# A change to a kernel

A Trainium2 kernel in raw Bass. Each change is traced through the code before it is run; then its result is given, and at the end why.

## The inputs

The reference program's inputs, by name, type and shape:

~~~text
L0_attn_x: float32 [4, 256, 256]
L0_attn_norm1_w: float32 [256]
L0_attn_left_W: float32 [256, 256]
L0_attn_left_b: float32 [256]
L0_attn_right_W: float32 [256, 256]
L0_attn_right_b: float32 [256]
L0_attn_conv_w: float32 [4, 256]
L0_attn_conv_b: float32 [256]
L0_attn_ga_W: float32 [256, 256]
L0_attn_ga_b: float32 [256]
L0_attn_gx_W: float32 [256, 256]
L0_attn_gx_b: float32 [256]
L0_attn_a_param: float32 [256]
L0_attn_out_W: float32 [256, 256]
L0_attn_out_b: float32 [256]
L0_attn_norm2_w: float32 [256]
L0_attn_up1_W: float32 [256, 768]
L0_attn_up1_b: float32 [768]
L0_attn_up2_W: float32 [256, 768]
L0_attn_up2_b: float32 [768]
L0_attn_down_W: float32 [768, 256]
L0_attn_down_b: float32 [256]
L0_ffn_gate_w: float32 [256, 8]
L0_ffn_w1: float32 [8, 256, 1024]
L0_ffn_b1: float32 [8, 1024]
L0_ffn_w2: float32 [8, 1024, 256]
L0_ffn_b2: float32 [8, 256]
L0_c: float32 [4, 256]
L0_wmod: float32 [256, 1536]
~~~

## The kernel

This version passes the check below. Parts that the changes do not touch are left out, as marked.

~~~python
from contextlib import ExitStack
import concourse.bass as bass
from concourse import mybir
ALU = mybir.AluOpType
ACT = mybir.ActivationFunctionType
F32 = mybir.dt.float32
F32R = mybir.dt.float32r
I32 = mybir.dt.int32
P = 128
HT = 512
CAP = 320
class Order:
    def __init__(self):
        self.filled, self.drained, self.at, self.next = [0] * 8, [0] * 8, {}, 0
    def take(self, key, drains=1, bank=None):
        b = self.next if bank is None else bank
        self.next = (b + 1) % 8
        self.filled[b] += 1
        self.at[key] = (b, self.filled[b], self.drained[b])
        self.drained[b] += drains
    def loop(self, key, bank):
        self.at[key] = (bank, self.filled[bank], self.drained[bank])
class Steps:
    def __init__(self, engine, sem):
        self.engine, self.sem, self.n = engine, sem, 0
    def mark(self, ins):
        ins.then_inc(self.sem, 1)
        self.n += 1
        return self.n
    def need(self, n):
        self.engine.wait_ge(self.sem, n)
    def link(self, ins):
        self.need(self.mark(ins))
def adaln_block(nc, I, out):
    B, S, D = I["L0_attn_x"].shape
    H = I["L0_attn_left_W"].shape[1]
    F = I["L0_attn_up1_W"].shape[1]
    _, E = I["L0_ffn_gate_w"].shape
    FE = I["L0_ffn_w1"].shape[2]
    T = B * S
    NH = T // HT
    TT = T // P
    TH = HT // P
    BH = HT // S
    KD, KH, KF, KE = D // P, H // P, F // P, FE // P
    TAPS = I["L0_attn_conv_w"].shape[0]
    PAD = TAPS - 1
    assert KD == 2 and KH == KD and KF == 6 and NH == 2 and BH == 2 and E == 8 and KE == 8
    EPACK = KD * FE
    assert KE * D == EPACK
# ... lines 51 to 105 left out
    with ctx:
        sem = lambda n: ctx.enter_context(nc.semaphore(n))
        bank = [ctx.enter_context(nc.psum_tensor(f"bank{b}", [P, HT], F32)) for b in range(8)]
# ... lines 109 to 111 left out
        def at(name, off, shape, dt=F32):
            return nc.alloc_sbuf_tensor_at(name, [P, *shape], dt, offset=off)
        def region(size):
            off = top[0]
            top[0] += (size + 31) // 32 * 32
            return off
        def new(name, shape, dt=F32):
            n = 4
            for s in shape:
                n *= s
            return at(name, region(n), shape, dt)
# ... lines 123 to 141 left out
        before = new("before", [E, E])
# ... lines 143 to 153 left out
        hT = new("hT", [KD, T])
        o_n = top[0]
        n_hi = new("n_hi", [KD, T], F32R)
        n_lo = new("n_lo", [KD, T], F32R)
        EB = EPACK * 4
        first = [("right", H), ("left", H), ("ga", H), ("gx", H), ("out", D)]
        NA = len(first) * KD * D
        o_wa = top[0]
        wa_hi, wa_lo = new("wa_hi", [len(first), KD, D], F32R), new("wa_lo", [len(first), KD, D], F32R)
        NM = KD * F
        second = ["up1", "up2", "down"]
        o_wm = top[0]
        wm_hi, wm_lo = new("wm_hi", [3, NM], F32R), new("wm_lo", [3, NM], F32R)
        o_raw = region(3 * NM * 4)
        raw_a = at("raw_a", o_raw, [len(first), KD, D])
        raw_m = at("raw_m", o_raw, [3, NM])
        o_x = region(TT * D * 4)
        x_tok, x2_tok = at("x_tok", o_x, [TT, D]), at("x2_tok", o_x, [TT, D])
        o_r1 = region(2 * KF * T * 4)
        TB = KD * T * 4
        u = at("u", o_r1, [KH, T])
        square = at("square", o_r1, [KD, T])
        xn = at("xn", o_r1 + TB, [KD, T])
        gel = at("gel", o_r1 + TB, [KH, T])
        u_hi, u_lo = at("u_hi", o_r1 + 2 * TB, [KH, T], F32R), at("u_lo", o_r1 + 3 * TB, [KH, T], F32R)
        y_hi, y_lo = at("y_hi", o_r1 + 4 * TB, [KH, T], F32R), at("y_lo", o_r1 + 5 * TB, [KH, T], F32R)
        v_hi, v_lo = at("v_hi", o_r1, [KF, T], F32R), at("v_lo", o_r1 + 3 * TB, [KF, T], F32R)
        HB = HT * 4
        o_t = region(12 * HB)
        tmp = at("tmp", o_t, [12, HT])
        wmod = at("wmod", o_t, [KD, 6 * D])
        xhat = at("xhat", o_t + 6 * HB, [TT, D])
        o_rbuf = top[0]
        rbuf = new("rbuf", [4, BH, S + PAD])
        e_raw1 = at("e_raw1", o_raw, [EPACK])
        e_raw2 = at("e_raw2", o_raw + EB, [EPACK])
        assert 4 * EB <= 6 * NM * 4 and 2 * EB <= 3 * NM * 4
        e1_hi, e1_lo = at("e1_hi", o_wm, [KD, FE], F32R), at("e1_lo", o_wm + EB, [KD, FE], F32R)
        e2_hi, e2_lo = at("e2_hi", o_wm + 2 * EB, [KE, D], F32R), at("e2_lo", o_wm + 3 * EB, [KE, D], F32R)
        cwT = at("cwT", o_r1 + 3 * TB, [T])
        xhat2 = at("xhat2", o_t, [TT, D])
        g_hi = at("g_hi", o_r1, [KE, T], F32R)
        g_lo = at("g_lo", o_r1 + KE * T * 4, [KE, T], F32R)
        g_raw = at("g_raw", o_r1 + 2 * KE * T * 4, [4, HT])
        acc = at("acc", o_xT, [TT, D])
        assert 2 * KE * T * 4 + 4 * HB <= 2 * KF * T * 4 + 12 * HB
        w1_hi, w1_lo, w2_hi, w2_lo = [], [], [], []
        for s, o in enumerate((o_wa, o_wm)):
            w1_hi.append(at(f"w1_hi{s}", o, [KD, FE], F32R))
            w1_lo.append(at(f"w1_lo{s}", o + EB, [KD, FE], F32R))
        for s, o in enumerate((o_wm + 2 * EB, o_n)):
            w2_hi.append(at(f"w2_hi{s}", o, [KE, D], F32R))
            w2_lo.append(at(f"w2_lo{s}", o + EB, [KE, D], F32R))
        assert 2 * EB <= 2 * NA * 4 and 4 * EB <= 6 * NM * 4 and 2 * EB <= 2 * TB
        h2_tok = at("h2_tok", o_r1, [TT, D])
        y_a, y_b = at("y_a", o_r1 + TB, [TT, D]), at("y_b", o_r1 + 2 * TB, [TT, D])
        CB4 = CAP * 4
        own_hi = at("own_hi", o_r1 + 3 * TB, [KE, CAP], F32R)
        own_lo = at("own_lo", o_r1 + 3 * TB + KE * CB4, [KE, CAP], F32R)
        assert 3 * TB + 2 * KE * CB4 <= 2 * KF * T * 4
        ST = (CAP + P - 1) // P
        LAST = CAP - (ST - 1) * P
        own_raw = at("own_raw", o_t, [4, CAP])
        o_c = o_t + 4 * CB4
        xe_hi = [at(f"xe_hi{s}", o_c + 2 * s * CB4, [KD, CAP], F32R) for s in range(2)]
        xe_lo = [at(f"xe_lo{s}", o_c + (4 + 2 * s) * CB4, [KD, CAP], F32R) for s in range(2)]
        xe_tok = [at(f"xe_tok{s}", o_c + 8 * CB4 + s * ST * D * 4, [ST, D]) for s in range(2)]
        assert 12 * CB4 + 2 * ST * D * 4 <= 12 * HB and 2 * ST * D * 4 <= 4 * BH * (S + PAD) * 4
        y_tok = [at(f"y_tok{s}", o_rbuf + s * ST * D * 4, [ST, D]) for s in range(2)]
        assert top[0] <= nc.sbuf_usable_end, (top[0], nc.sbuf_usable_end)
        ones = small[:, 0:1]
        eps_ln, eps_rms = small[:, 1:2], small[:, 2:3]
        def C(name, k=0):
            return cols[:, row[name] + k:row[name] + k + 1]
        def M(which, dt, b):
            return mod[:, 2 * which + dt, b:b + 1]
        SA, CA, GA, SB, CB, GB = range(6)
        x_view = I["L0_attn_x"].rearrange("b s d -> (b s) d").rearrange("(t p) d -> p t d", p=P)
        out_view = out.rearrange("b s d -> (b s) d").rearrange("(t p) d -> p t d", p=P)
        def packed(w):
            return w.rearrange("(k p) n -> p k n", p=P)
        x_in = [sem(f"x_in{h}") for h in range(NH)]
        vec_in, c_in, wmod_in, ffn_in = sem("vec_in"), sem("c_in"), sem("wmod_in"), sem("ffn_in")
        a_in = [sem(f"a_in_{n}") for n, _ in first]
        m_in = [sem(f"m_in_{n}") for n in second]
        wa_hi_done, wa_lo_done, wm_hi_done, wm_lo_done = (sem(n) for n in ("wa_hi_done", "wa_lo_done", "wm_hi_done", "wm_lo_done"))
        ident_done, consts_done = sem("ident_done"), sem("consts_done")
        silu_done, cT_done, mod_done = sem("silu_done"), sem("cT_done"), sem("mod_done")
        cols_done, gbb_done, lru_done, b1c_done = sem("cols_done"), sem("gbb_done"), sem("lru_done"), sem("b1c_done")
        mv_done, std_done, xhat_done = sem("mv_done"), sem("std_done"), sem("xhat_done")
# ... lines 244 to 262 left out
        own_done, own_hi_done, own_lo_done = sem("own_done"), sem("own_hi_done"), sem("own_lo_done")
        y_made = sem("y_made")
        y_out = [sem(f"y_out{s}") for s in range(2)]
        a_gathered = [sem(f"a_gathered{t}") for t in range(TT)]
        b_gathered = [sem(f"b_gathered{t}") for t in range(TT)]
        w1_hi_done, w1_lo_done, w2_hi_done, w2_lo_done = sem("w1_hi_done"), sem("w1_lo_done"), sem("w2_hi_done"), sem("w2_lo_done")
        raw1_in, raw2_in = sem("raw1_in"), sem("raw2_in")
        e1_hi_done, e1_lo_done = sem("e1_hi_done"), sem("e1_lo_done")
        e2_hi_done, e2_lo_done = sem("e2_hi_done"), sem("e2_lo_done")
# ... lines 272 to 279 left out
        def three(m, n):
            return ((m[0], n[0]), (m[0], n[1]), (m[1], n[0]))
        x_rows = nc.dram_tensor("x_rows", (E * CAP, D), F32, kind="Internal").ap()
        y_rows = nc.dram_tensor("y_rows", (E * CAP, D), F32, kind="Internal").ap()
        whole = (ST - 1) * P
        fills = (E * CAP + T - 1) // T
        def overflowed(engine):
            engine.wait_ge(overflow_done, 1)
            return engine.value_load(overflow[0:1, 0:1], min_val=0, max_val=1)
        block = ctx.enter_context(nc.Block())
        @block.sync
        def _(sp):
# ... lines 292 to 295 left out
                    sp.dma_start(wmod[:, :, 0:2 * D], packed(I["L0_wmod"])[:, :, 0:2 * D]).then_inc(wmod_in, 16)
            def load_a(n):
                sp.dma_start(raw_a[:, n], packed(I["L0_attn_" + first[n][0] + "_W"])).then_inc(a_in[n], 16)
            def load_m(n):
                sp.dma_start(raw_m[:, n].rearrange("p (k n) -> p k n", k=KF if second[n] == "down" else KD),
                             packed(I["L0_attn_" + second[n] + "_W"])).then_inc(m_in[n], 16)
            for n in range(4):
                load_a(n)
            sp.dma_start(wmod[:, :, 2 * D:], packed(I["L0_wmod"])[:, :, 2 * D:]).then_inc(wmod_in, 16)
            load_a(4)
            load_m(2)
            sp.wait_ge(wa_hi_done, len(first))
            sp.wait_ge(wa_lo_done, len(first))
            load_m(0)
            load_m(1)
            sp.wait_ge(wm_hi_done, 3)
            sp.wait_ge(wm_lo_done, 3)
            w1v = I["L0_ffn_w1"].rearrange("e (k p) n -> p e k n", p=P)
            w2v = I["L0_ffn_w2"].rearrange("e (k p) n -> p e k n", p=P)
            def load_w1(e):
                sp.dma_start(e_raw1[:].rearrange("p (e k n) -> p e k n", e=1, k=KD), w1v[:, bass.ds(e, 1)]).then_inc(raw1_in, 16)
            def load_w2(e):
                sp.dma_start(e_raw2[:].rearrange("p (e k n) -> p e k n", e=1, k=KE), w2v[:, bass.ds(e, 1)]).then_inc(raw2_in, 16)
            load_w1(0)
            load_w2(0)
            xr = I["L0_attn_x"].rearrange("b s d -> (b s) d")
            for first_row in range(0, E * CAP, T):
                n = min(T, E * CAP - first_row)
                sp.dma_start(x_rows[first_row:first_row + n], xr[0:n]).then_inc(rows_filled, 16)
            sp.wait_ge(rows_filled, 16 * fills)
            ov = overflowed(sp)
            with sp.If(ov == 0):
                def rows_of(buf, e):
                    r = buf.rearrange("(e c) d -> e c d", c=CAP)[bass.ds(e, 1)]
                    return (r[:, 0:whole].rearrange("e (k p) d -> p (e k) d", p=P), r[:, whole:].rearrange("e c d -> c e d"))
                def load_x(e, s):
                    a, b = rows_of(x_rows, e)
                    sp.dma_start(xe_tok[s][:, 0:ST - 1, :], a).then_inc(xe_in[s], 16)
                    sp.dma_start(xe_tok[s][0:LAST, ST - 1:ST, :], b).then_inc(xe_in[s], 16)
                def expert(i, s, last):
                    kept = (lambda v: v) if isinstance(i, int) else sp.snap
                    _, f5, _ = order.at[("rest", 1)]
                    e = kept(i * 2 + s)
                    behind, turned = kept(i * 2 + s + 1), kept(i * 2 + (s + f5))
                    if not last:
                        if s == 0:
                            sp.wait_ge(b_scattered, 16 * TT)
                        sp.wait_ge(filled[5], turned)
                        load_x(behind, 1 - s)
                        sp.wait_ge(w1_lo_done, behind)
                        load_w1(behind)
                        sp.wait_ge(w2_lo_done, behind)
                        load_w2(behind)
                    a, b = rows_of(y_rows, e)
                    sp.wait_ge(y_made, behind)
                    sp.dma_start(a, y_tok[s][:, 0:ST - 1, :]).then_inc(y_out[s], 16)
                    sp.dma_start(b, y_tok[s][0:LAST, ST - 1:ST, :]).then_inc(y_out[s], 16)
                sp.wait_ge(a_scattered, 16 * TT)
                load_x(0, 0)
                with sp.Fori(0, E // 2 - 1) as i:
                    expert(i, 0, False)
                    expert(i, 1, False)
                expert(E // 2 - 1, 0, False)
                expert(E // 2 - 1, 1, True)
                for p in range(TT // 2):
                    sp.wait_ge(acc_done, 2 * (p + 1))
                    sp.dma_start(out_view[:, 2 * p:2 * p + 2, :], y_b[:, 2 * p:2 * p + 2, :]).then_inc(stored, 16)
                sp.wait_ge(stored, 16 * (TT // 2))
            with sp.Else():
                sp.wait_ge(w1_lo_done, 1)
                sp.wait_ge(w2_lo_done, 1)
                load_w1(0)
                load_w2(0)
                with sp.Fori(1, E) as e:
                    sp.wait_ge(e1_hi_done, e)
                    sp.wait_ge(e1_lo_done, e)
                    load_w1(e)
                    sp.wait_ge(e2_hi_done, e)
                    sp.wait_ge(e2_lo_done, e)
                    load_w2(e)
                for hf in range(NH):
                    sp.wait_ge(acc_done, (hf + 1) * TH)
                    sp.dma_start(out_view[:, hf * TH:(hf + 1) * TH, :], acc[:, hf * TH:(hf + 1) * TH, :]).then_inc(stored, 16)
                sp.wait_ge(stored, 16 * NH)
        @block.tensor
        def _(pe):
            def begin(key):
                b, _, need = order.at[key]
                if need:
                    pe.wait_ge(drained[b], need)
                return b, bank[b]
            def end(ins, b):
                ins.then_inc(filled[b], 1)
            def until_drained(key, times=1):
                b, _, before_ = order.at[key]
                pe.wait_ge(drained[b], before_ + times)
            def transposes(key, src, n, rows_, step=P):
                b, ps = begin(key)
                for j in range(n):
                    ins = nc.tensor.transpose(ps[:, j * step:j * step + rows_], src(j), ident[0:rows_, 0:rows_])
                end(ins, b)
            def product(key, w, x, k, n=HT):
                b, ps = begin(key)
                for c in range(k):
                    for t, (l, r) in enumerate(three(w(c), x(c))):
                        ins = nc.tensor.matmul(ps[:, 0:n], l, r, start=(c == 0 and t == 0), stop=(c == k - 1 and t == 2))
                end(ins, b)
                return ins
            def mean_square(key, hf):
                b, ps = begin(key)
                for j in range(TH):
                    for dt in range(KD):
                        ins = nc.tensor.matmul(ps[:, j:j + 1], square[:, dt, hf * HT + j * P:hf * HT + (j + 1) * P], ones,
                                               start=(dt == 0), stop=(dt == KD - 1))
                end(ins, b)
            def spread(key, hf):
                b, ps = begin(key)
                for j in range(TH):
                    ins = nc.tensor.matmul(ps[:, j * P:(j + 1) * P], rinv[:, hf, j:j + 1].to_broadcast([P, P]), ident[:],
                                           start=True, stop=True)
                end(ins, b)
            hs = [slice(h * HT, (h + 1) * HT) for h in range(NH)]
# ... lines 418 to 430 left out
            def x_blocks(key, hf, src):
                for dt in range(KD):
                    transposes((key, hf, dt), lambda j: src[:, hf * TH + j, dt * P:(dt + 1) * P], TH, P)
# ... lines 434 to 453 left out
            def wa(n):
                return lambda m: lambda c: (wa_hi[:, n, c, m * P:(m + 1) * P], wa_lo[:, n, c, m * P:(m + 1) * P])
            def wm(n, k):
                w = [x[:, n].rearrange("p (k n) -> p k n", k=k) for x in (wm_hi, wm_lo)]
                return lambda m: lambda c: tuple(x[:, c, m * P:(m + 1) * P] for x in w)
            def split_of(hi, lo, hf):
                return lambda c: (hi[:, c, hs[hf]], lo[:, c, hs[hf]])
            def wa_ready(n):
                pe.wait_ge(wa_hi_done, n + 1)
                pe.wait_ge(wa_lo_done, n + 1)
            def wm_ready(n):
                pe.wait_ge(wm_hi_done, n)
                pe.wait_ge(wm_lo_done, n)
# ... lines 467 to 541 left out
            b, ps = begin("places")
            nc.tensor.matmul(ps[:, 0:TT * E], earlier[:], sel.rearrange("p t e -> p (t e)"), start=True, stop=False)
            nc.tensor.matmul(ps[:, TT * E:(TT + 1) * E], all_ones[:], sel[:, 0, :], start=False, stop=False)
            for t in range(TT):
                first_t = max(t + 1, 1)
                n = TT - first_t + (1 if t > 0 else 0)
                if n:
                    ins = nc.tensor.matmul(ps[:, first_t * E:(first_t + n) * E].rearrange("p (t e) -> p t e", e=E), all_ones[:],
                                           sel[:, t:t + 1, :].to_broadcast([P, n, E]), start=False, stop=(t == TT - 1))
            end(ins, b)
            pe.wait_ge(top_done, 1)
# ... lines 553 to 559 left out
            for p in range(TT // 2):
                b, ps = begin(("b2", p))
                for q in range(2):
                    t = 2 * p + q
                    ins = nc.tensor.matmul(ps[:, q * D:(q + 1) * D], cwT[0:E, t * P:(t + 1) * P], b2_row[0:E, :], start=True, stop=True)
                end(ins, b)
            def all_experts():
                pe.wait_ge(h2_hi, NH * KD)
                pe.wait_ge(h2_lo, NH * KD)
                with pe.Fori(0, E) as e:
                    pe.wait_ge(e1_hi_done, e + 1)
                    pe.wait_ge(e1_lo_done, e + 1)
                    for n in range(NH * KE):
                        hf, f = n // KE, n % KE
                        b, _, need = order.at[("s1", n % 4)]
                        pe.wait_ge(drained[b], e * (NH * KE // 4) + need + n // 4)
                        for c in range(KD):
                            for t, (l, r) in enumerate(three([x[:, c, f * P:(f + 1) * P] for x in (e1_hi, e1_lo)], split_of(n_hi, n_lo, hf)(c))):
                                ins = nc.tensor.matmul(bank[b][:], l, r, start=(c == 0 and t == 0), stop=(c == KD - 1 and t == 2))
                        end(ins, b)
                    pe.wait_ge(e2_hi_done, e + 1)
                    pe.wait_ge(e2_lo_done, e + 1)
                    for t8 in range(TT):
                        hf = t8 // TH
                        if t8 % TH == 0:
                            pe.wait_ge(eg_hi_done, e * NH * KE + (hf + 1) * KE)
                            pe.wait_ge(eg_lo_done, e * NH * KE + (hf + 1) * KE)
                        b, _, need = order.at[("rest", t8 % 4)]
                        pe.wait_ge(drained[b], e * (TT // 4) + need + t8 // 4)
                        ts_ = slice(t8 * P, (t8 + 1) * P)
                        for c in range(KE):
                            for t, (l, r) in enumerate(three((g_hi[:, c, ts_], g_lo[:, c, ts_]), (e2_hi[:, c, :], e2_lo[:, c, :]))):
                                ins = nc.tensor.matmul(bank[b][:, 0:D], l, r, start=(c == 0 and t == 0), stop=(c == KE - 1 and t == 2))
                        end(ins, b)
            slot_tiles = [(k, P) for k in range(ST - 1)] + [(ST - 1, LAST)]
            def turn(s):
                for dt in range(KD):
                    for k, n in slot_tiles:
                        ins = nc.tensor.transpose(bank[4 + dt][:, k * P:k * P + n], xe_tok[s][0:n, k, dt * P:(dt + 1) * P], ident[0:n, 0:n])
                    end(ins, 4 + dt)
            def expert(i, s, last):
                e = i * 2 + s
                pe.wait_ge(w1_hi_done, e + 1)
                pe.wait_ge(w1_lo_done, e + 1)
                pe.wait_ge(xe_hi_done, e * KD + KD)
                pe.wait_ge(xe_lo_done, e * KD + KD)
                for f in range(KE):
                    b, _, need = order.at[("s1", f % 4)]
                    pe.wait_ge(drained[b], e * (KE // 4) + need + f // 4)
                    for c in range(KD):
                        for t, (l, r) in enumerate(three([w[s][:, c, f * P:(f + 1) * P] for w in (w1_hi, w1_lo)], (xe_hi[s][:, c, :], xe_lo[s][:, c, :]))):
                            ins = nc.tensor.matmul(bank[b][:, 0:CAP], l, r, start=(c == 0 and t == 0), stop=(c == KD - 1 and t == 2))
                    end(ins, b)
                if not last:
                    pe.wait_ge(xe_in[1 - s], i * 32 + (32 if s == 0 else 64))
                    turn(1 - s)
                pe.wait_ge(w2_hi_done, e + 1)
                pe.wait_ge(w2_lo_done, e + 1)
                for k, n in slot_tiles:
                    b, _, need = order.at[("rest", 2 + k % 2)]
                    per = 1 if k % 2 else 2
                    pe.wait_ge(drained[b], e * per + need + k // 2)
                    for c in range(KE):
                        if k == 0:
                            pe.wait_ge(own_lo_done, e * KE + c + 1)
                        for t, (l, r) in enumerate(three([g[:, c, k * P:k * P + n] for g in (own_hi, own_lo)], (w2_hi[s][:, c, :], w2_lo[s][:, c, :]))):
                            ins = nc.tensor.matmul(bank[b][0:n, 0:D], l, r, start=(c == 0 and t == 0), stop=(c == KE - 1 and t == 2))
                    end(ins, b)
            ov = overflowed(pe)
            with pe.If(ov == 0):
# ... lines 630 to 634 left out
                with pe.Fori(0, E // 2 - 1) as i:
                    expert(i, 0, False)
                    expert(i, 1, False)
                expert(E // 2 - 1, 0, False)
                expert(E // 2 - 1, 1, True)
            with pe.Else():
                all_experts()
        @block.scalar
        def _(act):
            def full(key):
                b, n, _ = order.at[key]
                act.wait_ge(filled[b], n)
                return b, bank[b]
            def until_drained(key, times=1):
                b, _, before_ = order.at[key]
                act.wait_ge(drained[b], before_ + times)
            hs = [slice(h * HT, (h + 1) * HT) for h in range(NH)]
            for n, (name, k) in enumerate(names):
                v = I["L0_attn_" + name]
                v = v.rearrange("(k p) -> k p", p=P) if name != "conv_w" else v.rearrange("t (k p) -> (t k) p", p=P)
# ... lines 655 to 660 left out
            def a_hi(n):
                act.wait_ge(a_in[n], 16)
                nc.scalar.activation(wa_hi[:, n], raw_a[:, n], ACT.Copy).then_inc(wa_hi_done, 1)
            def m_hi(n):
                act.wait_ge(m_in[n], 16)
                nc.scalar.activation(wm_hi[:, n], raw_m[:, n], ACT.Copy).then_inc(wm_hi_done, 1)
            def ln_root(n):
                hf = (n - 1) % NH
                act.wait_ge(mv_done, n)
                nc.scalar.activation(std[:, hf * TH:(hf + 1) * TH], mv[:, hf * TH:(hf + 1) * TH, 1], ACT.Sqrt,
                                     bias=eps_ln).then_inc(std_done, 1)
            def squares(hf, key, times):
                for dt in range(KD):
                    until_drained((key, hf, dt), times)
                    nc.scalar.activation(square[:, dt, hs[hf]], hT[:, dt, hs[hf]], ACT.Square).then_inc(square_done, 1)
            def mean_root(key, hf):
                b, ps = full(key)
                nc.scalar.activation(rms[:, hf, :], ps[:, 0:TH], ACT.Sqrt, bias=eps_rms, scale=1.0 / D).then_inc(drained[b], 1)
            def hi_of_n(hf, key):
                for dt in range(KD):
                    until_drained(key, dt + 1)
                    nc.scalar.activation(n_hi[:, dt, hs[hf]], xn[:, dt, hs[hf]], ACT.Copy).then_inc(n_hi_done, 1)
            act.wait_ge(consts_done, 2)
            ln_root(1)
# ... lines 685 to 694 left out
            def right(hf, m):
                n = hf * KH + m
                b, ps = full(("right", hf, m))
                nc.scalar.activation(rbuf[:, n, :, PAD:], ps[:].rearrange("p (b s) -> p b s", b=BH), ACT.Identity,
                                     bias=C("right_b", m)).then_inc(drained[b], 1)
                nc.scalar.activation(u[:, m, hs[hf]], ps[:], ACT.Identity, bias=lru[:, 7, m:m + 1],
                                     scale=C("conv_w", PAD * KH + m)).then_inc(drained[b], 1)
            def u_hi_of(n):
                hf, m = n // KH, n % KH
                act.wait_ge(conv_done, n + 1)
                nc.scalar.activation(u_hi[:, m, hs[hf]], u[:, m, hs[hf]], ACT.Copy).then_inc(u_hi_done, 1)
            right(0, 0)
            right(0, 1)
# ... lines 708 to 723 left out
            for hf in range(NH):
                for dt in range(KD):
                    b, ps = full(("xr", hf, dt))
                    nc.scalar.activation(xT[:, dt, hs[hf]], ps[:], ACT.Copy).then_inc(drained[b], 1)
            m_hi(2)
            full(("gb", 1))
            for hf in range(NH):
                for m in range(KH):
                    for g, bias in enumerate(("ga_b", "gx_b")):
                        b, ps = full(("gate", hf, m, g))
                        nc.scalar.activation(tmp[:, 4 * g + hf * KH + m, :], ps[:], ACT.Sigmoid, bias=C(bias, m)).then_inc(drained[b], 1)
            act.wait_ge(lru_done, 2)
            for k in range(4):
                m = k % KH
                until_drained(("gate", k // KH, m, 0))
                nc.scalar.activation(tmp[:, 8 + k, :], tmp[:, k, :], ACT.Exp, scale=lru[:, 5, m:m + 1]).then_inc(lru_out, 1)
                act.wait_ge(lru_out, 2 * k + 1)
                nc.scalar.activation(tmp[:, k, :], tmp[:, k, :], ACT.Tanh, scale=lru[:, 6, m:m + 1]).then_inc(lru_out, 1)
            for k in range(4):
                act.wait_ge(lru_out, 2 * k + 2)
                nc.scalar.activation(tmp[:, k, :], tmp[:, k, :], ACT.Sqrt).then_inc(root_out, 1)
            m_hi(0)
            m_hi(1)
            for n in range(NH * KH):
                act.wait_ge(y_done, n + 1)
                nc.scalar.activation(y_hi[:, n % KH, hs[n // KH]], u[:, n % KH, hs[n // KH]], ACT.Copy).then_inc(y_hi_done, 1)
            for hf in range(NH):
                squares(hf, "out", 1)
                mean_root(("ms2", hf), hf)
            for hf in range(NH):
                hi_of_n(hf, ("rb2", hf))
            def v_hi_of(n):
                until_drained(("up2", n // KF, n % KF))
                nc.scalar.activation(v_hi[:, n % KF, hs[n // KF]], tmp[:, 4 + n % 4, :], ACT.Copy).then_inc(v_hi_done, 1)
            for n in range(NH * KF):
                b, ps = full(("up1", n // KF, n % KF))
                if n >= 4:
                    until_drained(("up2", (n - 4) // KF, (n - 4) % KF))
                nc.scalar.activation(tmp[:, n % 4, :], ps[:], ACT.Gelu, bias=C("up1_b", n % KF)).then_inc(drained[b], 1)
                if n >= 1:
                    v_hi_of(n - 1)
            v_hi_of(NH * KF - 1)
            act.wait_ge(raw1_in, 16)
            nc.scalar.activation(w1_hi[0][:], e_raw1[:].rearrange("p (k n) -> p k n", k=KD), ACT.Copy).then_inc(w1_hi_done, 1)
            ln_root(3)
            ln_root(4)
            for hf in range(NH):
                for p in range(2):
                    until_drained(("x2t", hf, p))
                    b, ps = full(("x2t", hf, p))
                    nc.scalar.activation(x2_tok[:, hf * TH + 2 * p:hf * TH + 2 * p + 2, :], ps[:].rearrange("p (q d) -> p q d", q=2),
                                         ACT.Copy).then_inc(drained[b], 1)
            until_drained("logits", 2)
            nc.scalar.activation(rt[:, 1, :, :], rt[:, 0, :, :], ACT.Exp).then_inc(exp_done, 1)
            for p in range(TT // 2):
                b, ps = full(("h2t", p))
                nc.scalar.activation(h2_tok[:, 2 * p:2 * p + 2, :], ps[:].rearrange("p (q d) -> p q d", q=2), ACT.Copy).then_inc(drained[b], 1)
            act.wait_ge(raw2_in, 16)
            nc.scalar.activation(w2_hi[0][:], e_raw2[:].rearrange("p (k n) -> p k n", k=KE), ACT.Copy).then_inc(w2_hi_done, 1)
            def all_experts():
                for hf in range(NH):
                    for dt in range(KD):
                        nc.scalar.activation(n_hi[:, dt, hs[hf]], hT[:, dt, hs[hf]], ACT.Copy).then_inc(h2_hi, 1)
                act.wait_ge(rest_done, TT // 2)
                with act.Fori(0, E) as e:
                    act.wait_ge(raw1_in, e * 16 + 32)
                    nc.scalar.activation(e1_hi[:], e_raw1[:].rearrange("p (k n) -> p k n", k=KD), ACT.Copy).then_inc(e1_hi_done, 1)
                    nc.scalar.activation(b1_now[:], b1c[:, bass.ds(e * KE, KE)], ACT.Copy).then_inc(bias_done, 1)
                    act.wait_ge(bias_done, e + 1)
                    for n in range(NH * KE):
                        hf, f = n // KE, n % KE
                        b, base, before_ = order.at[("s1", n % 4)]
                        act.wait_ge(filled[b], e * (NH * KE // 4) + base + n // 4 + 1)
                        act.wait_ge(g_free, e * NH * KE + n + 1)
                        nc.scalar.activation(g_raw[:, n % 4, :], bank[b][:], ACT.Gelu,
                                             bias=b1_now[:, f:f + 1]).then_inc(drained[b], 1)
                        act.wait_ge(drained[b], e * (NH * KE // 4) + before_ + n // 4 + 1)
                        nc.scalar.activation(g_hi[:, f, hs[hf]], g_raw[:, n % 4, :], ACT.Copy).then_inc(eg_hi_done, 1)
                        if n == 3:
                            act.wait_ge(raw2_in, e * 16 + 32)
                            nc.scalar.activation(e2_hi[:], e_raw2[:].rearrange("p (k n) -> p k n", k=KE), ACT.Copy).then_inc(e2_hi_done, 1)
            def x_hi(e, s):
                for dt in range(KD):
                    b, base, _ = order.at[("rest", dt)]
                    act.wait_ge(filled[b], e + base + 1)
                    nc.scalar.activation(xe_hi[s][:, dt, :], bank[b][:, 0:CAP], ACT.Copy).then_inc(xe_hi_done, 1)
            def expert(i, s, last):
                e = i * 2 + s
                act.wait_ge(bias_done, e + 1)
                for f in range(KE):
                    b, base, _ = order.at[("s1", f % 4)]
                    act.wait_ge(filled[b], e * (KE // 4) + base + f // 4 + 1)
                    if f >= 4:
                        act.wait_ge(own_lo_done, e * KE + f - 3)
                    nc.scalar.activation(own_raw[:, f % 4, :], bank[b][:, 0:CAP], ACT.Gelu, bias=b1_own[:, s, f:f + 1]).then_inc(drained[b], 1)
                    if f == 3 and not last:
                        act.wait_ge(raw1_in, e * 16 + 32)
                        nc.scalar.activation(w1_hi[1 - s][:], e_raw1[:].rearrange("p (k n) -> p k n", k=KD), ACT.Copy).then_inc(w1_hi_done, 1)
                if not last:
                    x_hi(e + 1, 1 - s)
                    act.wait_ge(raw2_in, e * 16 + 32)
                    nc.scalar.activation(w2_hi[1 - s][:], e_raw2[:].rearrange("p (k n) -> p k n", k=KE), ACT.Copy).then_inc(w2_hi_done, 1)
            ov = overflowed(act)
            with act.If(ov == 0):
                x_hi(0, 0)
                with act.Fori(0, E // 2 - 1) as i:
                    expert(i, 0, False)
                    expert(i, 1, False)
                expert(E // 2 - 1, 0, False)
                expert(E // 2 - 1, 1, True)
            with act.Else():
                all_experts()
        @block.vector
        def _(dve):
            st = Steps(dve, dve_step)
            def full(key):
                b, n, _ = order.at[key]
                dve.wait_ge(filled[b], n)
                return b, bank[b]
            def until_drained(key, times=1):
                b, _, before_ = order.at[key]
                dve.wait_ge(drained[b], before_ + times)
            hs = [slice(h * HT, (h + 1) * HT) for h in range(NH)]
            nc.vector.memset(small[:, 0:1], 1.0).then_inc(consts_done, 1)
            nc.vector.memset(small[:, 1:2], 1e-5)
            nc.vector.memset(small[:, 2:3], 1e-8).then_inc(consts_done, 1)
            pads = st.mark(nc.vector.memset(rbuf[:, :, :, 0:PAD], 0.0))
            for e in range(E):
                slot_base_ready = st.mark(nc.vector.memset(slot_base[:, e:e + 1], float(e * CAP + 1)))
            dve.sem_inc(g_free, 4)
            for s in range(2):
                dve.sem_inc(y_out[s], 32)
            def ln_stats(tile):
                for j, src in tile:
                    last = nc.vector.bn_stats(stat[:, j, :], src)
                st.link(last)
                for j, _ in tile:
                    last = nc.vector.bn_aggr(mv[:, j, :], stat[:, j, :])
                last.then_inc(mv_done, 1)
            def ln_apply(tile, dst, n, empties=None):
                hf = (n - 1) % NH
                dve.wait_ge(std_done, n)
                st.link(nc.vector.reciprocal(rstd[:, hf * TH:(hf + 1) * TH], std[:, hf * TH:(hf + 1) * TH]))
                for k, (j, src) in enumerate(tile):
                    last = nc.vector.tensor_scalar(dst[:, j, :], src, mv[:, j, 0:1], rstd[:, j:j + 1], ALU.subtract, ALU.mult)
                    if empties and k % 2 == 1:
                        last.then_inc(drained[empties[k // 2]], 1)
                return last
            def x_tiles(hf):
                return [(j, x_tok[:, j, :]) for j in range(hf * TH, (hf + 1) * TH)]
# ... lines 874 to 889 left out
            def modulate(key, hf, scale, shift):
                for dt in range(KD):
                    b, ps = full((key, hf, dt))
                    for q in range(BH):
                        bb = hf * BH + q
                        nc.vector.tensor_scalar(hT[:, dt, bb * S:(bb + 1) * S], ps[:, q * S:(q + 1) * S],
                                                M(scale, dt, bb), M(shift, dt, bb), ALU.mult, ALU.add).then_inc(drained[b], 1)
            modulate("xh", 0, CA, SA)
            modulate("xh", 1, CA, SA)
            def rms_inverse(key, hf, n):
                until_drained(key)
                nc.vector.reciprocal(rinv[:, hf, :], rms[:, hf, :]).then_inc(rinv_done, 1)
            def rms_apply(key, hf, src, w):
                b, ps = full(key)
                for dt in range(KD):
                    until_drained((src[0], hf, dt), src[1])
                for dt in range(KD):
                    ins = nc.vector.scalar_tensor_tensor(out=xn[:, dt, hs[hf]], in0=hT[:, dt, hs[hf]], scalar=C(w, dt), in1=ps[:],
                                                         op0=ALU.mult, op1=ALU.mult)
                    ins.then_inc(drained[b], 1)
                until_drained(key, 2)
            def rms_lo(key, hf, n):
                b, _, _ = order.at[key]
                for dt in range(KD):
                    dve.wait_ge(n_hi_done, KD * (n - 1) + dt + 1)
                    ins = nc.vector.tensor_tensor(n_lo[:, dt, hs[hf]], xn[:, dt, hs[hf]], n_hi[:, dt, hs[hf]].bitcast(F32), ALU.subtract)
                    ins.then_inc(n_lo_done, 1)
# ... lines 917 to 926 left out
            def bounded(g, s1, s2):
                st.mark(nc.vector.tensor_scalar(s1, g, 0.0, 2.0, ALU.is_ge, ALU.mult))
                st.link(nc.vector.tensor_scalar(s2, g, -1.0, None, ALU.mult))
                st.link(nc.vector.tensor_tensor(s2, s2, g, ALU.max))
                st.link(nc.vector.tensor_scalar(s2, s2, 0.25, None, ALU.max))
                st.link(nc.vector.scalar_tensor_tensor(out=g, in0=s1, scalar=-1.0, in1=s2, op0=ALU.add, op1=ALU.mult))
# ... lines 933 to 942 left out
            def conv(n):
                hf, m = n // KH, n % KH
                until_drained(("right", hf, m), 2)
                for k in range(PAD):
                    ins = nc.vector.scalar_tensor_tensor(
                        out=u[:, m, hs[hf]].rearrange("p (b s) -> p b s", b=BH), in0=rbuf[:, n, :, k:k + S],
                        scalar=C("conv_w", k * KH + m), in1=u[:, m, hs[hf]].rearrange("p (b s) -> p b s", b=BH),
                        op0=ALU.mult, op1=ALU.add)
                    if k < PAD - 1:
                        st.link(ins)
                ins.then_inc(conv_done, 1)
# ... lines 954 to 967 left out
            SERIES = 9
# ... lines 969 to 978 left out
            def u_of(k):
                return u[:, k % KH, hs[k // KH]]
# ... lines 981 to 984 left out
            for k in range(4):
# ... lines 986 to 989 left out
                for q in range(BH):
                    uq = u_of(k)[:, q * S:(q + 1) * S]
                    last = st.mark(nc.vector.tensor_tensor_scan(uq, tmp[:, 8 + k, q * S:(q + 1) * S], uq, 0.0, ALU.mult, ALU.add))
                st.need(last)
                until_drained(("left", k // KH, k % KH))
                nc.vector.tensor_tensor(u_of(k), gel[:, k % KH, hs[k // KH]], u_of(k), ALU.mult).then_inc(y_done, 1)
# ... lines 996 to 1026 left out
            def x2_tiles(hf):
                out_ = []
                for p in range(2):
                    b, ps = full(("x2t", hf, p))
                    out_ += [(hf * TH + 2 * p + q, ps[:, q * D:(q + 1) * D]) for q in range(2)]
                return out_
# ... lines 1033 to 1108 left out
            with dve.If(ov == 0):
                def x_lo(e, s):
                    for dt in range(KD):
                        b, base, _ = order.at[("rest", dt)]
                        dve.wait_ge(xe_hi_done, e * KD + dt + 1)
                        nc.vector.tensor_tensor(xe_lo[s][:, dt, :], bank[b][:, 0:CAP], xe_hi[s][:, dt, :].bitcast(F32), ALU.subtract).then_inc(xe_lo_done, 1)
                def expert(i, s, last):
                    e = i * 2 + s
                    nc.vector.tensor_copy(b1_own[:, s, :], b1c[:, bass.ds(e * KE, KE)]).then_inc(bias_done, 1)
                    for f in range(KE):
                        b, _, before_ = order.at[("s1", f % 4)]
                        dve.wait_ge(drained[b], e * (KE // 4) + before_ + f // 4 + 1)
                        nc.vector.tensor_copy(own_hi[:, f, :], own_raw[:, f % 4, :]).then_inc(own_hi_done, 1)
                        dve.wait_ge(own_hi_done, e * KE + f + 1)
                        nc.vector.tensor_tensor(own_lo[:, f, :], own_raw[:, f % 4, :], own_hi[:, f, :].bitcast(F32), ALU.subtract).then_inc(own_lo_done, 1)
                    if not last:
                        x_lo(e + 1, 1 - s)
                    dve.wait_ge(y_out[s], i * 32 + 32)
                    for k in range(ST):
                        n = P if k < ST - 1 else LAST
                        b, base, _ = order.at[("rest", 2 + k % 2)]
                        dve.wait_ge(filled[b], e * (1 if k % 2 else 2) + base + k // 2 + 1)
                        nc.vector.tensor_copy(y_tok[s][0:n, k, :], bank[b][0:n, 0:D]).then_inc(drained[b], 1)
                    for j, per in ((2, 2), (3, 1)):
                        b, _, before_ = order.at[("rest", j)]
                        dve.wait_ge(drained[b], e * per + before_ + per)
                    dve.sem_inc(y_made, 1)
                x_lo(0, 0)
                with dve.Fori(0, E // 2 - 1) as i:
                    expert(i, 0, False)
                    expert(i, 1, False)
                expert(E // 2 - 1, 0, False)
                expert(E // 2 - 1, 1, True)
                for y, w, gathered in ((y_a, w_a, a_gathered), (y_b, w_b, b_gathered)):
                    for t in range(TT):
# ... lines 1144 to 1146 left out
                        if y is y_a:
                            last = st.mark(nc.vector.tensor_tensor(x2_tok[:, t, :], x2_tok[:, t, :], y[:, t, :], ALU.add))
                        else:
                            nc.vector.tensor_tensor(y[:, t, :], x2_tok[:, t, :], y[:, t, :], ALU.add).then_inc(acc_done, 1)
                    st.need(last)
            with dve.Else():
                st.n = at_branch
# ... lines 1154 to 1177 left out
        def _(pool):
# ... lines 1179 to 1192 left out
            def until_drained(key, times=1):
                b, _, before_ = order.at[key]
                pool.wait_ge(drained[b], before_ + times)
            def lo(dst, whole, hi, done):
                nc.gpsimd.tensor_tensor(dst, whole, hi.bitcast(F32), ALU.subtract).then_inc(done, 1)
            def a_lo(n):
                pool.wait_ge(wa_hi_done, n + 1)
                lo(wa_lo[:, n], raw_a[:, n], wa_hi[:, n], wa_lo_done)
            def m_lo(n, done):
                pool.wait_ge(wm_hi_done, done)
                lo(wm_lo[:, n], raw_m[:, n], wm_hi[:, n], wm_lo_done)
            a_lo(0)
            a_lo(1)
            for n in range(NH * KH):
                hf, m = n // KH, n % KH
                if n == 2:
                    a_lo(2)
                    a_lo(3)
                pool.wait_ge(u_hi_done, n + 1)
                lo(u_lo[:, m, hs[hf]], u[:, m, hs[hf]], u_hi[:, m, hs[hf]], u_lo_done)
            a_lo(4)
            m_lo(2, 1)
            m_lo(0, 2)
            m_lo(1, 3)
            for n in range(NH * KH):
                hf, m = n // KH, n % KH
                pool.wait_ge(y_hi_done, n + 1)
                lo(y_lo[:, m, hs[hf]], u[:, m, hs[hf]], y_hi[:, m, hs[hf]], y_lo_done)
            for n in range(NH * KF):
                hf, m = n // KF, n % KF
                pool.wait_ge(v_hi_done, n + 1)
                lo(v_lo[:, m, hs[hf]], tmp[:, 4 + n % 4, :], v_hi[:, m, hs[hf]], v_lo_done)
            def w_lo(e, s, which):
                if which == 1:
                    pool.wait_ge(w1_hi_done, e + 1)
                    lo(w1_lo[s][:], e_raw1[:].rearrange("p (k n) -> p k n", k=KD), w1_hi[s][:], w1_lo_done)
                else:
                    pool.wait_ge(w2_hi_done, e + 1)
                    lo(w2_lo[s][:], e_raw2[:].rearrange("p (k n) -> p k n", k=KE), w2_hi[s][:], w2_lo_done)
            w_lo(0, 0, 1)
            ov = overflowed(pool)
            with pool.If(ov == 0):
                def scatter(t, rows_, slots, done):
                    nc.gpsimd.indirect_dma_start(rows_, bass.IndirectOffsetOnAxis(ap=slots[:, t:t + 1], axis=0), h2_tok[:, t, :], None).then_inc(done, 16)
                def gather(t, y, rows_, slots, done):
                    nc.gpsimd.indirect_dma_start(y[:, t, :], None, rows_, bass.IndirectOffsetOnAxis(ap=slots[:, t:t + 1], axis=0)).then_inc(done, 16)
                pool.wait_ge(rows_filled, 16 * fills)
                pool.wait_ge(slots_done, 1)
                for t in range(TT):
                    until_drained(("h2t", t // 2))
                    scatter(t, x_rows[0:(E - 1) * CAP], slot_a, a_scattered)
                pool.wait_ge(slots_done, 2)
                pool.wait_ge(a_scattered, 16 * TT)
                for t in range(TT):
                    scatter(t, x_rows, slot_b, b_scattered)
                w_lo(0, 0, 2)
                def expert(i, s):
                    w_lo(i * 2 + s + 1, 1 - s, 1)
                    w_lo(i * 2 + s + 1, 1 - s, 2)
                with pool.Fori(0, E // 2 - 1) as i:
                    expert(i, 0)
                    expert(i, 1)
                expert(E // 2 - 1, 0)
                pool.wait_ge(y_out[0], 32 * (E // 2 + 1))
                pool.wait_ge(y_out[1], 32 * (E // 2))
                for t in range(TT):
                    gather(t, y_a, y_rows[0:(E - 1) * CAP], slot_a, a_gathered[t])
                pool.wait_ge(y_out[1], 32 * (E // 2 + 1))
                for t in range(TT):
                    gather(t, y_b, y_rows, slot_b, b_gathered[t])
            with pool.Else():
                w_lo(0, 0, 2)
                with pool.Fori(0, E) as e:
                    pool.wait_ge(e1_hi_done, e + 1)
                    lo(e1_lo[:], e_raw1[:].rearrange("p (k n) -> p k n", k=KD), e1_hi[:], e1_lo_done)
                    pool.wait_ge(e2_hi_done, e + 1)
                    lo(e2_lo[:], e_raw2[:].rearrange("p (k n) -> p k n", k=KE), e2_hi[:], e2_lo_done)
_OUT_SHAPE = (4, 256, 256)
def kernel(**inputs):
    import numpy as np
    import concourse.bacc as bacc
    from concourse.bass_utils import run_bass_kernel_spmd
    nc = bacc.Bacc("TRN2", target_bir_lowering=False, num_devices=1)
    arrays, aps = {}, {}
    for name, a in inputs.items():
        a = np.ascontiguousarray(a)
        arrays[f"in_{name}"] = a
        aps[name] = nc.dram_tensor(f"in_{name}", a.shape, mybir.dt.from_np(a.dtype), kind="ExternalInput").ap()
    out = nc.dram_tensor("out_x", _OUT_SHAPE, F32, kind="ExternalOutput").ap()
    adaln_block(nc, aps, out)
    return run_bass_kernel_spmd(nc, [arrays], core_ids=[0]).results[0]["out_x"]
~~~

## The check

Each version is built for the chip and then run in the instruction-level simulator with its race detector on. The run must end, and the outputs must be finite and agree with the reference within bounds. A version can fail by a data race, a semaphore race, a deadlock, NaN or inf, wrong values, a read of memory that it has not written, or a refusal by the build. The simulator fills memory that was never written with NaN and refuses most reads of bytes that still belong to an earlier tile.

## Change 1, to the kernel above

~~~diff
--- before.py
+++ after.py
@@ -201,7 +201,7 @@
         for s, o in enumerate((o_wa, o_wm)):
             w1_hi.append(at(f"w1_hi{s}", o, [KD, FE], F32R))
             w1_lo.append(at(f"w1_lo{s}", o + EB, [KD, FE], F32R))
-        for s, o in enumerate((o_wm + 2 * EB, o_n)):
+        for s, o in enumerate((o_n, o_wm + 2 * EB)):
             w2_hi.append(at(f"w2_hi{s}", o, [KE, D], F32R))
             w2_lo.append(at(f"w2_lo{s}", o + EB, [KE, D], F32R))
         assert 2 * EB <= 2 * NA * 4 and 4 * EB <= 6 * NM * 4 and 2 * EB <= 2 * TB
@@ -332,31 +332,36 @@
                     a, b = rows_of(x_rows, e)
                     sp.dma_start(xe_tok[s][:, 0:ST - 1, :], a).then_inc(xe_in[s], 16)
                     sp.dma_start(xe_tok[s][0:LAST, ST - 1:ST, :], b).then_inc(xe_in[s], 16)
-                def expert(i, s, last):
+                def expert(i, s, to_come):
                     kept = (lambda v: v) if isinstance(i, int) else sp.snap
                     _, f5, _ = order.at[("rest", 1)]
                     e = kept(i * 2 + s)
-                    behind, turned = kept(i * 2 + s + 1), kept(i * 2 + (s + f5))
-                    if not last:
+                    ahead, turned, ahead2 = kept(i * 2 + s + 1), kept(i * 2 + (s + f5)), kept(i * 2 + s + 2)
+                    if to_come >= 1:
                         if s == 0:
                             sp.wait_ge(b_scattered, 16 * TT)
                         sp.wait_ge(filled[5], turned)
-                        load_x(behind, 1 - s)
-                        sp.wait_ge(w1_lo_done, behind)
-                        load_w1(behind)
-                        sp.wait_ge(w2_lo_done, behind)
-                        load_w2(behind)
+                        load_x(ahead, 1 - s)
+                    if to_come >= 2:
+                        sp.wait_ge(w1_lo_done, ahead2)
+                        load_w1(ahead2)
+                        sp.wait_ge(w2_lo_done, ahead2)
+                        load_w2(ahead2)
                     a, b = rows_of(y_rows, e)
-                    sp.wait_ge(y_made, behind)
+                    sp.wait_ge(y_made, ahead)
                     sp.dma_start(a, y_tok[s][:, 0:ST - 1, :]).then_inc(y_out[s], 16)
                     sp.dma_start(b, y_tok[s][0:LAST, ST - 1:ST, :]).then_inc(y_out[s], 16)
+                sp.wait_ge(w1_lo_done, 1)
+                load_w1(1)
                 sp.wait_ge(a_scattered, 16 * TT)
                 load_x(0, 0)
+                sp.wait_ge(w2_lo_done, 1)
+                load_w2(1)
                 with sp.Fori(0, E // 2 - 1) as i:
-                    expert(i, 0, False)
-                    expert(i, 1, False)
-                expert(E // 2 - 1, 0, False)
-                expert(E // 2 - 1, 1, True)
+                    expert(i, 0, 2)
+                    expert(i, 1, 2)
+                expert(E // 2 - 1, 0, 1)
+                expert(E // 2 - 1, 1, 0)
                 for p in range(TT // 2):
                     sp.wait_ge(acc_done, 2 * (p + 1))
                     sp.dma_start(out_view[:, 2 * p:2 * p + 2, :], y_b[:, 2 * p:2 * p + 2, :]).then_inc(stored, 16)
@@ -763,6 +768,8 @@
                 if n >= 1:
                     v_hi_of(n - 1)
             v_hi_of(NH * KF - 1)
+            act.wait_ge(raw2_in, 16)
+            nc.scalar.activation(w2_hi[0][:], e_raw2[:].rearrange("p (k n) -> p k n", k=KE), ACT.Copy).then_inc(w2_hi_done, 1)
             act.wait_ge(raw1_in, 16)
             nc.scalar.activation(w1_hi[0][:], e_raw1[:].rearrange("p (k n) -> p k n", k=KD), ACT.Copy).then_inc(w1_hi_done, 1)
             ln_root(3)
@@ -778,9 +785,8 @@
             for p in range(TT // 2):
                 b, ps = full(("h2t", p))
                 nc.scalar.activation(h2_tok[:, 2 * p:2 * p + 2, :], ps[:].rearrange("p (q d) -> p q d", q=2), ACT.Copy).then_inc(drained[b], 1)
-            act.wait_ge(raw2_in, 16)
-            nc.scalar.activation(w2_hi[0][:], e_raw2[:].rearrange("p (k n) -> p k n", k=KE), ACT.Copy).then_inc(w2_hi_done, 1)
             def all_experts():
+                act.wait_ge(w2_lo_done, 1)
                 for hf in range(NH):
                     for dt in range(KD):
                         nc.scalar.activation(n_hi[:, dt, hs[hf]], hT[:, dt, hs[hf]], ACT.Copy).then_inc(h2_hi, 1)
@@ -816,7 +822,7 @@
                     if f >= 4:
                         act.wait_ge(own_lo_done, e * KE + f - 3)
                     nc.scalar.activation(own_raw[:, f % 4, :], bank[b][:, 0:CAP], ACT.Gelu, bias=b1_own[:, s, f:f + 1]).then_inc(drained[b], 1)
-                    if f == 3 and not last:
+                    if f == 1 and not last:
                         act.wait_ge(raw1_in, e * 16 + 32)
                         nc.scalar.activation(w1_hi[1 - s][:], e_raw1[:].rearrange("p (k n) -> p k n", k=KD), ACT.Copy).then_inc(w1_hi_done, 1)
                 if not last:
@@ -1230,6 +1236,7 @@
                     pool.wait_ge(w2_hi_done, e + 1)
                     lo(w2_lo[s][:], e_raw2[:].rearrange("p (k n) -> p k n", k=KE), w2_hi[s][:], w2_lo_done)
             w_lo(0, 0, 1)
+            w_lo(0, 0, 2)
             ov = overflowed(pool)
             with pool.If(ov == 0):
                 def scatter(t, rows_, slots, done):
@@ -1245,7 +1252,6 @@
                 pool.wait_ge(a_scattered, 16 * TT)
                 for t in range(TT):
                     scatter(t, x_rows, slot_b, b_scattered)
-                w_lo(0, 0, 2)
                 def expert(i, s):
                     w_lo(i * 2 + s + 1, 1 - s, 1)
                     w_lo(i * 2 + s + 1, 1 - s, 2)
@@ -1261,7 +1267,6 @@
                 for t in range(TT):
                     gather(t, y_b, y_rows, slot_b, b_gathered[t])
             with pool.Else():
-                w_lo(0, 0, 2)
                 with pool.Fori(0, E) as e:
                     pool.wait_ge(e1_hi_done, e + 1)
                     lo(e1_lo[:], e_raw1[:].rearrange("p (k n) -> p k n", k=KD), e1_hi[:], e1_lo_done)
~~~

### Trace

1. Hunks in the diff's order.
- Layout: the addresses of the two `w2_hi`/`w2_lo` slots swap. Slot 0 goes to `o_n`, slot 1 to `o_wm + 2 * EB`.
- Sync, `expert`: `last` becomes `to_come`. Weights are loaded for `ahead2` (e+2); `w1(1)` and `w2(1)` are loaded before the loop. Touches `e_raw1`, `e_raw2`, `raw1_in`, `raw2_in`, `w1_lo_done`, `w2_lo_done`.
- Scalar: the copy into `w2_hi[0]` moves up to just after `v_hi_of(NH * KF - 1)`.
- Scalar, `all_experts`: gains `act.wait_ge(w2_lo_done, 1)`.
- Scalar, `expert`: the `w1_hi[1 - s]` copy moves from f == 3 to f == 1.
- Pool: `w_lo(0, 0, 2)` moves before the branch, out of both arms.

2. Sizes. FE = 8·128 = 1024, EB = 2·1024·4 = 8192 bytes, TB = 2·1024·4 = 8192. `w2_hi[0]` therefore covers exactly `n_hi`, and `w2_lo[0]` at `o_n + EB` covers exactly `n_lo`. Slot 1 ends at `o_wm + 32768`, within 6·1536·4 = 36864. No region grows.

3. Does the early `w2_hi[0]` copy overwrite `n_hi` while TensorE still reads it? The up1 and up2 products are the last printed users of `n_hi`/`n_lo`. `v_hi_of(11)` begins with `until_drained(("up2", 1, 5))`; a drain of that bank follows its fill, and the fill is incremented by the last up2 matmul. The Trainium skill's page on TensorE states that matmuls start and complete in program order, so every earlier product has finished too. VectorE's `rms_lo` reads of `n_hi` precede `n_lo_done`, which those products must have awaited (the PE wait itself is in lines left out). The new copy comes after that wait on ScalarE's queue, so the bytes are free.

4. Could the router read `n_hi` or `n_lo` after this point? Its lines are left out. The printed scalar code from up1 onward writes `n_hi` only inside `all_experts`, and counts it with `h2_hi`. A value of the second norm would have no hi part there before the branch, so no printed line shows such a reader.

5. Is `w2_lo[0]` safe over `n_lo`? Pool's `w_lo(0, 0, 2)` waits for `w2_hi_done >= 1`, incremented by the copy of step 3, so the order carries over. Its inputs are `e_raw2` and `w2_hi[0]`, both SBUF and both written: `act.wait_ge(raw2_in, 16)` covers the load, and `w2_hi_done` covers the hi. GpSimd touches no PSUM here.

6. Can the earlier `raw2_in` wait block ScalarE for ever? Sync issues `load_w1(0)` and `load_w2(0)` after `wm_hi_done >= 3` and `wm_lo_done >= 3`. `m_hi(2)`, `m_hi(0)`, `m_hi(1)` lie earlier on ScalarE, and Pool's `m_lo` calls come before its y and v loops. Nothing in that chain needs the later copy. It ends.

7. Raw buffers, first trip. `load_w1(1)` follows `w1_lo_done >= 1`. Pool's lo 0 read `e_raw1` and itself waited for hi 0, so both readers are done. `raw1_in` goes 16 to 32. `load_w2(1)` follows `w2_lo_done >= 1` likewise. Both lo's are now before Pool's branch, so sync cannot be held by the scatters.
 Expert 0: `ahead2` = 2. The wait `w1_lo_done >= 2` needs lo of expert 1, hence ScalarE at f == 1 of expert 0, which waits `raw1_in >= 32`: satisfied by the prologue. Then `load_w1(2)` brings 48. `w2_lo_done >= 2` needs `x_hi(1, 1)`, hence `turn(1)`, hence `load_x(1)`, which is issued above it in the same trip.

8. Middle trip, i = 1, s = 1, e = 3: `ahead` 4, `ahead2` 5. `load_x(4, 0)` first; `w1_lo_done >= 5` means experts 0 to 4 are split, then `load_w1(5)`. ScalarE in expert 3 waits 3·16+32 = 80 = five loads (0 to 4), and load 4 was issued in trip 2. Load 5 cannot raise the count before that wait is passed, since it follows lo 4, which follows hi 4. One DMA is in flight on each of `raw1_in` and `raw2_in`, so the skill's warning that a shared DMA semaphore can be filled by a second transfer does not apply to them.

9. Last trips. The loop runs i = 0, 1, 2, so e = 0 to 5 load 2 to 7. Expert 6 has `to_come` 1: only `load_x(7, 1)`. Expert 7 has 0. ScalarE in expert 6 waits 6·16+32 = 128 = eight loads. The counts agree, and `bass.ds(7, 1)` is in bounds. `y_made >= ahead` is the old e+1. Is there a cycle through it? Expert e's rest needs `w2_lo` work of experts up to e only, whose loads are issued in trip e-2 or the prologue; nothing asks for a load queued behind that `y_made`.

10. f == 1: is `w1_hi[1 - s]` still read? Expert e-1 used it. ScalarE at f == 1 has waited `filled` for expert e's own product f = 1, and TensorE finishes expert e-1 earlier in order. In expert 0 the bytes at `o_wm` are `wm_hi`/`wm_lo`, last read by the down product, before the router on TensorE. Pool's `w1_lo[1 - s]` follows `w1_hi_done`.

11. `w2` slot reuse. For e = 0, `w2_hi[1]` lands on `o_wm + 16384`, clear of `w1_lo[1]`, which ends there; the old `wm` bytes are dead as in step 10. For e = 1, `w2_hi[0]` for expert 2 is written after `x_hi(2, 0)`, whose `turn(0)` follows expert 1's first products, which follow expert 0's reads of `w2[0]`. Ordered.

12. Overflow arm. `all_experts` overwrites `n_hi`, which Pool read as `w2_hi[0]`: does something order it? The new `act.wait_ge(w2_lo_done, 1)` does. VectorE's `n_lo` write is left out; it must read `n_hi`, so an `h2_hi` wait would put it after Pool's lo write too. `e2_hi` now overlies dead `wm` bytes only. Sync's `w1_lo_done`/`w2_lo_done >= 1` are met before Pool's branch, so the removed call in the Else leaves no unmet wait.

13. Builder side: one more snapped value per expert on sync (`ahead2`). The Trainium skill gives no register limit; three snaps were already there, and the growth is slight.

14. Weighing. No fault found. The riskiest new access is the early `w2_hi[0]`/`w2_lo[0]` write over `n_hi`/`n_lo`, closed by `until_drained(("up2", n // KF, n % KF))` with n = 11, and in the overflow arm by `act.wait_ge(w2_lo_done, 1)`. Residual doubt lies in the left-out router lines. The forecast is a pass.

Verdict before the run: it passes the check (chance of passing: 89 in 100).

### Result

The version passed the check.

## Why change 1 passed

A near version failed with a data race:

~~~text
RaceCondition: Single-core race (core 0)
WRITE(w2_hi0_122) without proper synchronization with prior op READ(wm_hi_86) which is PE instruction #394, but this WRITE is only synchronized with PE instructions through #380.
Prior Instruction I-803 :  PE Matmult out=[dt.float32@bank2_set:[[512, 128], [1, 512]]] in=[dt.float32r@v_lo_101_set+4096:[[6144, 128], [1, 512]], dt.float32r@wm_hi_86_set+4096:[[4608, 128], [1, 128]]] start_tensor_calc=False stop_tensor_calc=False tile_size=(128, 128) tile_position=(0, 0) 
[cut]
~~~

From that version to this one:

~~~diff
--- before.py
+++ after.py
@@ -202,5 +202,5 @@
             w1_hi.append(at(f"w1_hi{s}", o, [KD, FE], F32R))
             w1_lo.append(at(f"w1_lo{s}", o + EB, [KD, FE], F32R))
-        for s, o in enumerate((o_wm + 2 * EB, o_n)):
+        for s, o in enumerate((o_n, o_wm + 2 * EB)):
             w2_hi.append(at(f"w2_hi{s}", o, [KE, D], F32R))
             w2_lo.append(at(f"w2_lo{s}", o + EB, [KE, D], F32R))
@@ -787,4 +787,5 @@
                 nc.scalar.activation(h2_tok[:, 2 * p:2 * p + 2, :], ps[:].rearrange("p (q d) -> p q d", q=2), ACT.Copy).then_inc(drained[b], 1)
             def all_experts():
+                act.wait_ge(w2_lo_done, 1)
                 for hf in range(NH):
                     for dt in range(KD):
~~~

The place most likely to break is ScalarE's `w2_hi[0]` copy, now issued right after `v_hi_of(NH * KF - 1)`, while the down product can still be running. `for s, o in enumerate((o_n, o_wm + 2 * EB)):` keeps it right: slot 0 lies over `n_hi`/`n_lo`, and `until_drained(("up2", n // KF, n % KF))` with n = 11 orders the copy behind the last up2 matmul. By the Trainium skill's page on TensorE, matmuls complete in program order.

The near version made the same early copy with slot 0 at `o_wm + 2 * EB`, byte 16384. There `wm_hi` (18432 bytes) still holds part of the down weights. The message names the pair: the `w2_hi0` write against a Matmult reading `wm_hi` at `+4096`. Read as elements, that is byte 16384, chunk 4 of the down matrix, and the paired `v_lo` operand also begins chunk 4. The write was ordered only through PE #380; the read is #394. In the kernel before the change the copy came after `full(("h2t", p))`, which protected the same address.

The swap puts Pool's read of `w2_hi[0]` on `n_hi`, so `all_experts` gains `act.wait_ge(w2_lo_done, 1)` before rewriting it. Omitting that line alone is not run. The deciding rule, that one engine's overwrite must be synchronized with another engine's earlier reads of the same bytes, is what the message applies to this pair; the addresses come from the code.

On a chip. No chip run of this version is shown, and a pass in the simulator leaves that open.

The trace in hindsight. The forecast was right. Step 3 decided it: the up products are the last readers of the second norm in `n_hi`/`n_lo`, and the wait on the last up2 drain orders the copy behind them. Its words "last printed users" are false: the matmul lines of the up products are left out, and `all_experts` on TensorE, which is printed, reads `n_hi` and `n_lo` later, after they are rewritten. Step 7's "sync cannot be held by the scatters" holds only for the two lo waits: `sp.wait_ge(a_scattered, 16 * TT)` still stands before `load_w2(1)`. Neither slip changes the forecast. The sizes in step 2 (8192, 32768, 36864) and the counts 32, 80 and 128 in steps 7 to 9 stand. Step 3 rested partly on the left-out PE waits, step 4 on the left-out router lines, step 12 on an unseen VectorE wait, and step 13 on a guess about registers. The pass settles step 13 and the race doubts of steps 3 and 4 in the simulator; it does not show that the overflow arm of step 12 was taken. The trace did not say why the old slot would fail under the early copy.

To carry over. When a weight copy is moved earlier into a buffer that overlays other data, find the last reader of those bytes and check that a wait before the copy covers it. If the overlay is moved instead, check the later writers of its new bytes on both branches.
